# A change to a kernel

A Trainium2 kernel in Tile. Each change is traced through the code before it is run; then its result is given, and at the end why.

## The inputs

From the reference program:

~~~python
kernel_name = 'mk_gnn_preln_d1_gnn_r16_673c24'
~~~

The reference program's inputs, by name, type and shape:

~~~text
x: float32 [1024, 512]
src: int32 [16384]
dst: int32 [16384]
L0_gnn_cond: float32 [16, 256, 512]
L0_gnn_bn_w: float32 [512]
L0_gnn_bn_b: float32 [512]
L0_gnn_gcn_in_w: float32 [512, 512]
L0_gnn_gcn_in_b: float32 [512]
L0_gnn_gcn_out_w: float32 [512, 512]
L0_gnn_gcn_out_b: float32 [512]
L0_gnn_Wq: float32 [4, 512, 512]
L0_gnn_Wk: float32 [4, 512, 512]
L0_gnn_Wv: float32 [4, 512, 512]
L0_gnn_Wo: float32 [4, 512, 512]
L0_gnn_ln2_w: float32 [4, 512]
L0_gnn_ln2_b: float32 [4, 512]
L0_gnn_ln3_w: float32 [4, 512]
L0_gnn_ln3_b: float32 [4, 512]
L0_gnn_geglu_w: float32 [4, 512, 4096]
L0_gnn_geglu_b: float32 [4, 4096]
L0_gnn_ffo_w: float32 [4, 2048, 512]
L0_gnn_ffo_b: float32 [4, 512]
~~~

## The kernel

This version passes the check below. Parts that the changes do not touch are left out, as marked.

~~~python
from contextlib import ExitStack, contextmanager, nullcontext
from itertools import islice
import concourse.bass as bass
import concourse.tile as tile
from concourse import mybir
from concourse.masks import make_identity
from concourse._compat import with_exitstack
F32 = mybir.dt.float32
F16 = mybir.dt.float16
BF16 = mybir.dt.bfloat16
F32R = mybir.dt.float32r
I32 = mybir.dt.int32
U16 = mybir.dt.uint16
# ... lines 14 to 16 left out
P = 128
# ... lines 18 to 49 left out
):
# ... lines 51 to 69 left out
    slots = ctx.enter_context(tc.tile_pool(name="slots", bufs=35))
    work = ctx.enter_context(tc.tile_pool(name="work", bufs=10))
# ... lines 72 to 89 left out
        before = next((i for i in reversed(traced) if i.engine == engine), None)
# ... lines 91 to 112 left out
    def t512(name, dtype=F32):
        return work.tile([P, 512], dtype, tag="t512", name=name)
    def slot(name):
        return slots.tile([P, 2, 512], F32, tag="slot", name=name)
# ... lines 117 to 173 left out
    def scaled(xts, mv, rstd, name, to=None):
        xns = []
        for i, xt in enumerate(xts):
            xn = to[i] if to else t512(f"xn_{name}_{i}")
# ... lines 178 to 211 left out
    def turn_cond(g, by=(0, 1), each=lambda ins: ins):
# ... lines 213 to 223 left out
    def fetch_cond(g):
        if g < NG:
            raw_conds[g] = [t512(f"cond_{g}_{i}") for i in range(2 * MB)]
            for i, ctile in enumerate(raw_conds[g]):
                nc.sync.dma_start(
                    ctile, cond[2 * g + i // MB, (i % MB) * P:(i % MB + 1) * P, :]
                )
# ... lines 231 to 285 left out
    def plain(to, left, c, right, of=range(KC)):
# ... lines 287 to 346 left out
    fetch_cond(0)
    raw_wk = load_w(Wk[0], "wk_0")
    fetch_cond(1)
# ... lines 350 to 359 left out
    at = 0
# ... lines 361 to 422 left out
    (_, load_act, load_pe, load_dve, _), (unsorted,) = nc.values_load_multi_w_load_instructions(total_out, min_val=0,
                                                                   max_val=2 * P)
# ... lines 425 to 501 left out
        for _ in project_steps(*args):
# ... lines 503 to 534 left out
    def count(t):
# ... lines 536 to 558 left out
        for j, when in list(counted.items()):
            if t - when >= 8:
                if j % 2:
                    degrees(j // 2, C[j // 2], t512(f"part_{j // 2}"))
# ... lines 563 to 631 left out
    with ExitStack() as behind:
# ... lines 633 to 640 left out
        for _ in steps:
            pass
        rsqrt(pdeg[:, :NB - 1], "deg", to=root[:, :NB - 1])
        begin("k1", 0, raw_wk, raw_x[0, 1])
        first_v = bank("begun_v0")
        with tc.issue_after(load_dve.ins):
            for j in counted:
                if j % 2:
                    degrees(j // 2, C[j // 2], t512(f"part_{j // 2}"))
                    save_counts(j // 2)
        with tc.issue_after(degrees.last.ins):
            plain(first_v, raw_x[0, 0], 0, raw_wv, range(3))
        value_last = next(i for i in reversed(nc.cur_bb.bb.instructions)
                          if i.engine == mybir.EngineType.PE)
    last = small.tile([P, NB], F32, tag=f"rs_y{NB}", name="last_deg", bufs=4)[:, :1]
    nc.vector.tensor_copy(last, pdeg[:, NB - 1:NB])
    with tc.If(unsorted > 0, label="stray"):
        count_any()
        first = next(i for i in nc.cur_bb.bb.instructions if i.engine == mybir.EngineType.PE)
        tc.add_manual_dep(first, value_last.name, mybir.DependencyInfo(
            mybir.DependencyClass.NoSync, mybir.DependencyReason.DATA))
    plain(first_v, raw_x[0, 0], 0, raw_wv, range(3, KC))
    def of_twelve_bits(rows):
        return [t.bitcast(F32R) for t in rows]
    def aggregate(parts, name, emit):
        for ds in [(0, 1), *((d,) for d in range(2, NB))]:
            pa = [bank(f"agg_{name}_{d}") for d in ds]
            for s in range(NB):
                for d, to in zip(ds, pa):
                    for i, part in enumerate(parts):
                        nc.tensor.matmul(to, counts[d][:, s, :], part[s],
                                         start=(s == 0 and i == 0),
                                         stop=(s == NB - 1 and i == 1))
            for d, to in zip(ds, pa):
                emit(d, to)
    def aggregate_turned(pa, counts, parts, sources, half, stop):
        for k in range(KC):
            for s in sources:
                for i, part in enumerate(parts):
                    nc.tensor.matmul(pa[k], part[s][:, k * P:(k + 1) * P],
                                     counts[s][:, half * 512:(half + 1) * 512],
                                     start=s == 0 and i == 0,
                                     stop=stop and s == sources[-1] and i == 1,
                                     skip_group_check=True)
            yield k
    def add_left_turned(left, rows, pas):
        for d in range(NB):
            nc.sync.dma_start(left.rearrange("p a b -> p (a b)"), left_dram[d])
            c0 = d % 4 * P
            for k in range(KC):
                for part in rows:
                    for s in range(NB):
                        nc.tensor.matmul(pas[d // 4][k][:, c0:c0 + P],
                                         part[s][:, k * P:(k + 1) * P], by_sources(left)[:, s, :],
                                         start=False, stop=False, skip_group_check=True)
    graph.close()
    parts_pool = graph.enter_context(tc.tile_pool(name="parts", bufs=NB))
    high_rows = [parts_pool.tile([P, 512], F32, tag="high", name=f"high_{nb}") for nb in range(NB)]
    parts_in = of_twelve_bits(high_rows), of_twelve_bits(rows_of("hs_low"))
    for nb in range(NB):
        own, hi = hs_in[nb], high_rows[nb]
        nc.scalar.mul(parts_in[0][nb], own, root[:, nb:nb + 1])
        nc.vector.scalar_tensor_tensor(parts_in[1][nb], own, root[:, nb:nb + 1], hi, OP.mult,
                                       OP.subtract)
        if nb == 0:
            nc.scalar.copy(begun["v0"][0][:, 0, :], first_v)
            rsqrt(last, "deg_last", to=root[:, NB - 1:NB])
    def into_h(d, pa):
        nc.vector.scalar_tensor_tensor(h[d], pa, root[:, d:d + 1], h[d], OP.mult, OP.add)
    def acc_tile(name):
        return accs.tile([P, 512], F32, tag="acc", name=name)
    def turn(xn, to_halves, c0, wcol, bcol, name, by=(0, 1), each=lambda ins: ins):
        pt = transposed(xn, name, each)
        for k in range(KC):
            to = to_halves[k // 2][:, k % 2, c0:c0 + P]
            of = pt[:, k * P:(k + 1) * P]
            w, b = cols[:, wcol + k:wcol + k + 1], cols[:, bcol + k:bcol + k + 1]
            if by[k % 2]:
                nc.vector.tensor_scalar(to, of, w, b, OP.mult, OP.add)
            else:
                nc.scalar.activation(to, of, AF.Identity, bias=b, scale=w)
    class Across:
        def __init__(self, t, name):
            self.t, self.name, self.turned = t, name, None
            self.halves = t.bitcast(U16).rearrange("p (c w) -> p w c", w=2)
        def send(self):
            planes, self.turned = (work.tile([P, 2, 512], U16, tag="t512", name=f"{n}_{self.name}")
                                   for n in ("pl", "tu"))
            nc.vector.tensor_copy(planes, self.halves)
            nc.sync.dma_start(self.turned.rearrange("p w (k n) -> p (w k) n", n=P),
                              planes.rearrange("p w c -> p (w c)"), transpose=True)
        def land(self):
            nc.vector.tensor_copy(self.halves, self.turned)
    def scores(l, g, qT, kT):
        c0 = (g % 4) * P
        probs = {}
        banks = [bank(f"sc_{l}_{g}_{u}") for u in range(4)]
        for c2 in range(2):
            for a in range(2):
                for j in range(2):
                    pj = slice(j * DH, (j + 1) * DH)
                    for b in range(2):
                        pin(nc.tensor.matmul(
                            banks[2 * c2 + j][b * NPG:(b + 1) * NPG, a * M:(a + 1) * M],
                            qT[g // 4][c2][pj, a, c0 + b * NPG:c0 + (b + 1) * NPG],
                            kT[c2][pj, a, b * M:(b + 1) * M], start=True, stop=True))
        nmax = {}
        def largest(u):
            if u < 4:
                nmax[u] = small.tile([P, 2], F32, tag="nmax", name=f"nmax_{l}_{g}_{u}")
                nc.vector.tensor_reduce(nmax[u], banks[u].rearrange("p (a m) -> p a m", a=2),
                                        AX.X, OP.max, negate=True)
        largest(0)
        largest(1)
        for u in range(4):
            ps3 = banks[u].rearrange("p (a m) -> p a m", a=2)
            pr = t512(f"pr_{l}_{g}_{u}")
            pr3 = pr.rearrange("p (a m) -> p a m", a=2)
            tot = small.tile([P, 2], F32, tag="tot", name=f"tot_{l}_{g}_{u}")
            for a in range(2):
                nc.scalar.activation(pr3[:, a, :], ps3[:, a, :], AF.Exp,
                                     bias=nmax[u][:, a:a + 1], accum_out=tot[:, a:a + 1])
            inv = small.tile([P, 2], F32, tag="inv", name=f"inv_{l}_{g}_{u}")
            nc.vector.reciprocal(inv, tot)
            largest(u + 2)
            for a in range(2):
                scores.last = nc.vector.tensor_scalar(pr3[:, a, :], pr3[:, a, :], inv[:, a:a + 1],
                                                      None, OP.mult)
            probs[u] = Across(pr, f"{l}_{g}_{u}")
        return probs
    def mix(l, g, probs, v, hooks, each=pin):
        po = bank(f"po_{l}_{g}")
        def weigh(c2, pTs):
            for a in range(2):
                c = 2 * c2 + a
                for b in range(2):
                    for m in range(MB):
                        for j in range(2):
                            n0 = c * P + b * NPG
                            at = (a * MB + m) * P + b * NPG
                            each(nc.tensor.matmul(
                                po[j * DH:(j + 1) * DH, n0:n0 + NPG],
                                v[b][:, m, c * P + j * DH:c * P + (j + 1) * DH],
                                pTs[j][:, at:at + NPG],
                                start=(m == 0), stop=(m == MB - 1)))
        turned = [], []
        for u in range(4):
            pT = probs[u].t
            if probs[u].turned is None:
                pt, pT = transposed(pT, f"pr_{l}_{g}_{u}", each), t512(f"pT_{l}_{g}_{u}")
                if u % 2:
                    nc.vector.tensor_copy(pT, pt)
                else:
                    nc.scalar.copy(pT, pt)
            turned[u // 2].append(pT)
        for hook in hooks:
            hook()
        for c2, pTs in enumerate(turned):
            weigh(c2, pTs)
        parts = high, low, third = [t512(f"o{n}_{l}_{g}") for n in "hls"]
        mix.last = nc.scalar.mul(twelve_bits(high), po, INWARD * TINY)
        def rest():
            nc.vector.scalar_tensor_tensor(twelve_bits(low), high, -1.0 / TINY, po, OP.mult, OP.add)
            mix.last = nc.vector.tensor_tensor(twelve_bits(third), high, low, OP.subtract)
            return parts
        return rest
    def attn_out(l, g, left, right, each=lambda ins: ins):
        y, x = bank(f"oy_{l}_{g}"), bank(f"ox_{l}_{g}")
        for which, to in enumerate((y, y, x)):
            for c in range(HP):
                each(nc.tensor.matmul(to, twelve_bits(left[which])[:, c * P:(c + 1) * P],
                                      twelve_bits(right[which][c]),
                                      start=c == 0 and which != 1, stop=c == HP - 1 and which != 0,
                                      skip_group_check=True))
            if which == 1:
                nc.vector.scalar_tensor_tensor(h[g], y, 1.0 + TINY, h[g], OP.mult, OP.add)
# ... lines 817 to 923 left out
    def halves(l, half, weights, right, f):
        def of_column(c):
            cv = l * 2 * DFF // P + c
            gate = t512(f"gg_{l}_{half}_{c}")
# ... lines 928 to 942 left out
    def right_beside(name, x, h, s):
        low = slot(f"gl_{name}")
        nc.scalar.mul(h.bitcast(F32R), x, INWARD / TINY)
        less = [t512(f"gt_{name}_{k}") for k in range(2)]
# ... lines 947 to 959 left out
        for at in range(0, x.shape[-1], 512):
# ... lines 961 to 965 left out
    class Chunk:
        def __init__(self, l, r, c):
            self.n, self.c = f"{l}_{r}_{c}", c
            self.cv = l * 2 * DFF // P + r * KC + c
            self.x = [flat(slot(f"gxa_{self.n}")), t512(f"gxb_{self.n}")]
# ... lines 971 to 985 left out
        def split_steps(self, low, t):
            if low:
                last = three_halves(f"gs2_{self.n}")
                all_to = [[t512(f"g{n}b_{self.n}") for n in "hls"],
# ... lines 990 to 1080 left out
    class StagedChunk(Chunk):
# ... lines 1082 to 1092 left out
        def load_rest(self):
            short = [t512(f"gb{i}_{self.n}") for i in range(3)]
# ... lines 1095 to 1100 left out
    class Gated:
# ... lines 1102 to 1107 left out
        def store(self, c, halves=range(2)):
            for s in halves:
# ... lines 1110 to 1216 left out
    def scaled_by_act(blocks, mv, root, name):
# ... lines 1218 to 1221 left out
        def scale(*which):
            for i in which or range(n):
                nb = blocks[i]
                xns[nb] = t512(f"xn_{name}_{nb}")
# ... lines 1226 to 1239 left out
    def turn_first(l, blocks, by=((0, 1),)):
# ... lines 1241 to 1254 left out
    def load_counts():
        again = [t.bitcast(F32R).rearrange("p a b -> p (a b)") for t in slots_of(NB, "ce")]
        for to, of in zip(again, c_dram):
            nc.gpsimd.dma_start(to, of.rearrange("p d n -> p (d n)"))
        nc.sync.dma_start(dinv_dram.rearrange("n p -> p n"), dinv)
        row = [t512(f"dinv_{half}") for half in range(2)]
# ... lines 1261 to 1287 left out
    for l in range(L):
# ... lines 1289 to 1348 left out
        else:
# ... lines 1350 to 1358 left out
            fetch_cond(2)
# ... lines 1360 to 1375 left out
                if blocks:
                    of = [h[nb] for nb in blocks]
                    name = f"ln3_{l}_{blocks[0]}"
                    xns.update(zip(blocks, scaled(of, *moments(of, name), name)))
        def ln3_turn(nb, by=(0, 1), each=lambda ins: ins):
            turn(xns.pop(nb), ln3T[nb // 4], nb % 4 * P, LN3W + l * KC, LN3B + l * KC,
                 f"ln3_{l}_{nb}", by, each)
        def ln3_sums(t, *blocks, third=nc.gpsimd):
            at = slice(blocks[0] % 4 * P, (blocks[-1] % 4 + 1) * P)
            b11, b12, b21, b22 = (ln3T[i][k][:, :, at] for k in range(2) for i in range(2))
            s0, s1, s2 = (x[:, :, at] for x in ln3S)
            t.tensor_tensor(s0, b12, b11, OP.subtract)
            t.tensor_tensor(s1, b22, s0, OP.subtract)
            third.tensor_tensor(s2, b21, s1, OP.subtract)
        def ln3_last_sum(t, *blocks):
            at = slice(blocks[0] % 4 * P, (blocks[-1] % 4 + 1) * P)
            b12, b22 = (ln3T[1][k][:, :, at] for k in range(2))
            t.tensor_tensor(b12, b22, b12, OP.subtract)
        if l == 0:
            nc.vector.tensor_tensor(x_shift, x_mean.rearrange(
                "p a (b c) -> p (a b) c", c=2)[:, :, 0], x_root, OP.mult)
            nc.vector.tensor_scalar(x_shift, x_shift, -1.0, None, OP.mult)
        fetched = {}
        def fetch_x(nb):
            if not fetched:
                fetched["bias"] = three_halves(f"bias_out_{l}")[:, :D]
                with waiting_for(scores.last, mybir.EngineType.SP):
                    load_row(gcn_out_b, 0, "bias_out", fetched["bias"])
            fetched[nb] = acc_tile(f"x_again_{nb}")
            nc.sync.dma_start(fetched[nb], x[nb * P:(nb + 1) * P, :])
        def base_of(nb):
            xt, bias_out, xn = fetched.pop(nb), fetched["bias"], acc_tile(f"again_{nb}")
            nc.scalar.activation(xn, xt, AF.Relu, bias=x_shift[:, nb:nb + 1],
                                 scale=x_root[:, nb:nb + 1])
            nc.vector.tensor_tensor(xt, xt, bias_out, OP.add)
            nc.vector.tensor_tensor(xt, xt, xn, OP.add)
            nc.sync.dma_start(base_dram[nb], xt)
        ffb = []
        def add_bias(t, *blocks):
            if not ffb:
                with waiting_for(scores.last, mybir.EngineType.SP):
                    ffb.append(load_row(ffo_b, l * D, f"ffb_{l}"))
            for nb in blocks:
                t.tensor_tensor(h[nb], h[nb], ffb[0], OP.add)
        mv_kept = mv_first[0]
        def scale_kept():
            root = deviations(mv_kept, f"ln3_{l}_0")
            scaled_by_act(range(4), mv_kept, root, f"ln3_{l}")()
        def nothing():
            pass
        ends = []
        staging = staged(l)
        for g in range(NG - 2):
            if not g:
                probs = scores(l, g, qT, kTs.pop(g))
                for u in range(4):
                    probs[u].send()
            wo_flow = out_parts(l, wo) if not g else iter(())
            wo = next(wo_flow, wo)
            if g in (1, 2):
                fetch_x(2 * l + g - 1)
            k = keys(l, g + 1, wk, 1 if l == 0 and g == 0 else 0)
            for i, u in enumerate(k):
                u.begin()
                if not i:
                    for end in ends:
                        end()
                if i > 1:
                    k[i - 2].end()
                if not g and i < 3:
                    probs[i].land()
                    if i == 2:
                        probs[3].land()
                if i % 2 and g > 2:
                    next(staging)
                next(wo_flow, None)
            k[-2].end()
            for _ in wo_flow:
                pass
            if l:
                load_parts(l, g + 2)
            v = values(l, g + 1, wv)
            oT = mix(l, g, probs, vs.pop(g), (k[-1].end, v[0].begin))
            probs = scores(l, g + 1, qT, kTs.pop(g + 1))
            with tc.issue_after(scores.last.ins):
                oT = oT()
                for u in range(4):
                    probs[u].send()
            if g in (1, 2):
                with tc.issue_after(scores.last.ins), \
                        waiting_for(scores.last, mybir.EngineType.Activation):
                    base_of(2 * l + g - 1)
            if l == 0:
                fetch_cond(g + 3)
                split_cond(g + 2, None if g else scores.last)
            v[1].begin()
            v[0].end()
            if g > 1:
                next(staging, None)
            v[2].begin()
            v[1].end()
            pieces = attn_out(l, g, oT, wo, pin)
            next(pieces)
            if g in (3, 5):
                moments_into(mv_kept[:, 2 * (g - 3):2 * (g - 1)], [h[g - 3], h[g - 2]],
                             f"ln3_{l}_{g - 3}")
            v[3].begin()
            for u in range(2):
                probs[u].land()
            next(pieces)
            v[2].end()
            next(pieces, None)
            for u in range(2, 4):
                probs[u].land()
            ends = [v[3].end]
            if g == NG - 3:
                scale_kept()
            if l == 0 and g + 3 < NG:
                turn_cond(g + 3, each=pin)
            if 1 < g < NG - 3:
                next(staging)
            if g == NG - 3:
                add_bias(nc.vector, *range(4))
        assert next(staging, None) is None
        g = NG - 2
        last = l == L - 1
        f_first = Gated(l, 0)
        Chunk.rights = {}
        chunks = [(r, c) for r in range(1, R) for c in range(KC)]
        ready = []
        def load():
            if chunks:
                ready.append(Chunk(l, *chunks.pop(0)))
        def sum_chunk(n):
            if n < len(ready):
                ready[n].sums()
        def begin_split(n, low, t=nc.gpsimd):
            flow = ready[n].split_steps(low, t) if n < len(ready) else iter(())
            next(flow, None)
            return flow
        rights = {}
        def split_right(i, x, at=None, pool=False):
            if i not in rights:
                rights[i] = slots_of(3, f"gr_{l}_{i}")
            h, low, third = rights[i]
            pieces = [slice(0, 2)] if at else [slice(0, 1), slice(1, 2)]
            at = at or slice(0, 512)
            nc.scalar.mul(twelve_bits(h)[:, :, at], x[:, :, at], INWARD / TINY)
            for k in pieces:
                nc.vector.scalar_tensor_tensor(twelve_bits(low)[:, k, at], x[:, k, at], 1.0 / TINY,
                                               h[:, k, at], OP.mult, OP.subtract)
            yield
            for k in pieces:
                if pool:
                    more = t512(f"gt_{l}_{i}_{k.start}")[:, None, :]
                    nc.scalar.mul(more, h[:, k, at], TINY)
                    nc.gpsimd.tensor_tensor(twelve_bits(third)[:, k, at], low[:, k, at], more,
                                            OP.subtract)
                else:
                    nc.vector.scalar_tensor_tensor(twelve_bits(third)[:, k, at], h[:, k, at], -TINY,
                                                   low[:, k, at], OP.mult, OP.add)
        def split_early(i):
            for _ in split_right(i, ln3T[0][i]):
                pass
        def split_late(at):
            flows = [split_right(i, x, at) for i, x in late]
            for _ in range(2):
                for flow in flows:
                    next(flow, None)
        take_ln3()
        weights = HalfWeights(l)
        with in_order(mybir.EngineType.DVE):
            k = keys(l, g + 1, wk)
            k[0].begin()
            for end in ends:
                end()
            ln3_turn(0, (1, 1), pin)
# ... lines 1553 to 1582 left out
        half_0 = halves(l, 0, weights, [rights[i] for i in (0, 1)], f_first)
        half_1 = halves(l, 1, weights, [rights.setdefault(i, slots_of(3, f"gr_{l}_{i}"))
# ... lines 1585 to 1665 left out
        for _ in range(2):
# ... lines 1667 to 1679 left out
        before, short = None, iter(())
# ... lines 1681 to 1737 left out
        for _ in range(2):
            next(first_unit)
        for _ in before:
# ... lines 1741 to 1811 left out
    turned = [[[], [], []] for _ in range(2)]
    def split_turned(half, i):
        for part, t in zip(turned[half], left_parts(aT[half][i:i + 1], f"at_{half}_{i}")):
# ... lines 1815 to 1820 left out
    for nb in range(NB):
        of, at = turned[nb // 4], slice(nb % 4 * P, (nb % 4 + 1) * P)
# ... lines 1823 to 1863 left out
~~~

## The check

Each version is built for the chip and then run in the instruction-level simulator with its race detector on. The run must end, and the outputs must be finite and agree with the reference within bounds. A version can fail by a data race, a semaphore race, a deadlock, NaN or inf, wrong values, a read of memory that it has not written, or a refusal by the build. The simulator fills memory that was never written with NaN and refuses most reads of bytes that still belong to an earlier tile. Tile gives a tile its slot at its first write; tiles of one tag take their slots in the order in which the code first writes them, while other ready work may be reordered; a deadlock over slots is found when the kernel is built. The race detector takes semaphore waits and drains, with what follows from them, as order. Queue order serves between TensorE's matmuls and transposes, except in the row-tile case below; on another engine it does not order a compute instruction's write after an earlier compute instruction's read, whatever the distance. It also counts as data races, when nothing orders them, two engines on one PSUM bank and 32-partition quadrant, reads included; two matmuls from different row tiles of one tiling mode into one bank and quadrant; and two Pool instructions in which different Q7 cores both read or both write the same 16 partitions, the cores being counted from each operand's start partition. A wait on an engine's compute instruction covers its earlier compute instructions. Most reads of SBUF or PSUM bytes last written under another tensor's name are refused, padding included.

## Change 1, to the kernel above

~~~diff
--- before.py
+++ after.py
@@ -1456,6 +1456,8 @@
                 load_parts(l, g + 2)
             v = values(l, g + 1, wv)
             oT = mix(l, g, probs, vs.pop(g), (k[-1].end, v[0].begin))
+            if l == 0:
+                fetch_cond(g + 3)
             probs = scores(l, g + 1, qT, kTs.pop(g + 1))
             with tc.issue_after(scores.last.ins):
                 oT = oT()
@@ -1466,7 +1468,6 @@
                         waiting_for(scores.last, mybir.EngineType.Activation):
                     base_of(2 * l + g - 1)
             if l == 0:
-                fetch_cond(g + 3)
                 split_cond(g + 2, None if g else scores.last)
             v[1].begin()
             v[0].end()
~~~

### Trace

1. The diff, hunk by hunk.
 - Hunk 1 adds `if l == 0: fetch_cond(g + 3)` between `oT = mix(...)` and `probs = scores(l, g + 1, ...)`. It touches `raw_conds[g + 3]`, tag "t512" of pool `work` (`bufs=10`), and DMAs issued by SP.
 - Hunk 2 deletes the same call after the sends, before `split_cond(g + 2, ...)`. No bank, shape or semaphore changes.

2. Sizes. `banks[u].rearrange("p (a m) -> p a m", a=2)` and the `pr` view, also `a=2`, over 512 columns give M = 256, so with P = 128, MB = 2. `raw_conds[g] = [t512(...) for i in range(2 * MB)]` is therefore four tiles of one slot each. `g in (3, 5)` together with `g == NG - 3` agrees with NG = 8. In any case the guard `if g < NG` lets the fetch run at g=0, where group 3 is fetched.

3. Operands of the moved DMA. Source rows `cond[2 * g + i // MB, ...]` and destination `ctile` are unchanged, from DRAM to SBUF on an SP queue. Each tile is still written before `turn_cond(g + 3, each=pin)`. Is any read left without its writer? No: the fetch moves earlier, so the writer still precedes its reader. This closes.

4. The order of first writes under "t512" from `mix` on, before the change: `high` (1), four `pr` from `scores` (5), `low` and `third` in `rest()` (7), then `planes`/`turned` of the four sends, then four cond tiles. At the moment `third` is written, seven of these tiles are live, so it fits. The sends ask for more slots than remain, but by then `third` exists: `attn_out` can read all three parts and free three slots, and `land` frees the `turned` tiles.

5. The order after the change: `high` (1), cond 0..3 (5), `pr` 0..3 (9), `low` (10), `third` (11). Tiles of one tag get slots in code order of first write, so `third` cannot overtake the cond tiles or `pr`. Question: can any of the ten earlier tiles be released before `third` is written?

6. `high` and `low`: `nc.vector.tensor_tensor(twelve_bits(third), high, low, OP.subtract)` reads both, so neither can be released before `third` has its slot. Both also feed `attn_out`.

7. `pr` 0..3: `Across(pr, ...)` keeps each as `self.t`. `send` reads it, `land` writes it back through `self.halves`, and the next trip's `mix` reads it in `weigh` as `pT = probs[u].t`. `turned`, which `land` needs, is itself a "t512" tile first written after `third`. So no `pr` can be released first.

8. Cond 0..3: the printed consumer is `turn_cond(g + 3, each=pin)` near the end of the trip, after `pieces = attn_out(l, g, oT, wo, pin)` has been walked. `split_cond(g + 2, ...)` concerns the previous group. The bodies of `pin` and `turn_cond` are left out; by its use, `pin` holds TensorE instructions in traced order. In `attn_out` the pass `which == 2` multiplies `twelve_bits(left[which])`, which is `third`, and is pinned. The pinned transposes of cond then come after a matmul that needs `third`.

9. The cycle at g=0: `third` needs a slot; cond's slots wait for the pinned transposes; these wait for the matmul on `third`. `pr` waits for `turned` and the next `mix`, both behind `third`. `high` and `low` wait for `third` itself. All ten slots are held by exactly these tiles, even if every older "t512" tile has been released.

10. Could reordering escape it? The scheduler may advance other ready work, but no ready work frees one of the ten. An escape would need the transposes of cond to run ahead of the pinned `attn_out` matmuls, against the `pin` argument. Also, `oT = oT()` stands under `tc.issue_after(scores.last.ins)`, which ties `low` and `third` behind `scores.last`, the last of the `tensor_scalar` instructions on `pr` in `scores`, on VectorE and so does not let them go earlier.

11. Remaining places: for g=1..4 the same count recurs; from g=5 on the fetch does nothing under `g < NG`. No PSUM bank or new engine pairing arises, and the generated waits cover slot reuse by the DMA, so no race shows.

12. Weighing: the slot cycle is met while Tile schedules the first trip with l=0, before any simulation. The one uncertainty is the unseen body of `pin`. The forecast is a deadlock over "t512" slots found when the kernel is built.

Verdict before the run: it deadlocks (chance of passing: 7 in 100).

### Result

The version deadlocked.

~~~text
DeadlockException: Deadlock detected!
Tile os_0_0_6155 (needed by I-6226, InstTensorTensor from kernel.py::804) is waiting for a slot of tag 't512' of pool 'work' (bufs=10); all of that tag's slots are held by cond_3_0_6157, cond_3_1_6158, cond_3_2_6159, cond_3_3_6160, oh_0_0_6153, ol_0_0_6154, pr_0_1_0_6189, pr_0_1_1_6199, pr_0_1_2_6209, pr_0_1_3_6217.
If the tiles on a line above must be live at the same time, raise bufs= for their tag or give some of them another tag.
  line 1861, in kernel: with _tile.TileContext(nc) as tc:
~~~

## Trying a fix

Steps 5 to 9 found this fault: kernel.py::804 writes `os_0_0_6155`, the `third` of step 6, while `oh_0_0_6153`, `ol_0_0_6154`, four `cond_3_*` and four `pr_0_1_*` hold all `bufs=10`. Fetching only two cond tiles early brings `third` to nine; the other two return to the later place.

~~~diff
--- before.py
+++ after.py
@@ -222,8 +222,11 @@
         raw_x[0, g] = t
     raw_conds, raw_x = {}, {}
-    def fetch_cond(g):
+    def fetch_cond(g, start=0, stop=None):
         if g < NG:
-            raw_conds[g] = [t512(f"cond_{g}_{i}") for i in range(2 * MB)]
-            for i, ctile in enumerate(raw_conds[g]):
+            if not start:
+                raw_conds[g] = []
+            for i in range(2 * MB)[start:stop]:
+                ctile = t512(f"cond_{g}_{i}")
+                raw_conds[g].append(ctile)
                 nc.sync.dma_start(
                     ctile, cond[2 * g + i // MB, (i % MB) * P:(i % MB + 1) * P, :]
@@ -1458,5 +1461,5 @@
             oT = mix(l, g, probs, vs.pop(g), (k[-1].end, v[0].begin))
             if l == 0:
-                fetch_cond(g + 3)
+                fetch_cond(g + 3, 0, MB)
             probs = scores(l, g + 1, qT, kTs.pop(g + 1))
             with tc.issue_after(scores.last.ins):
@@ -1469,4 +1472,5 @@
                     base_of(2 * l + g - 1)
             if l == 0:
+                fetch_cond(g + 3, MB)
                 split_cond(g + 2, None if g else scores.last)
             v[1].begin()
~~~

From `high` to `third` the count is 1 + 2 + 4 + 2 = 9 of ten slots. The sends then wait for `attn_out` to release its parts, and nothing printed in `attn_out` needs the sends. After the late fetch the live tiles are as in the passing version. The risk is two older t512 tiles kept across a later trip, likely only through left-out staging code; no space is added. Chance of passing: 83 in 100.

The patched version passed the check.

The run confirms the pass: with two cond tiles early, `third` is ninth of ten and the build finds an order; nothing was run on a chip. The patch cures the fault for the check and adds no wait by hand. It gives up half of the change: the second pair of cond tiles is again first written after the sends. The run does not show which slots the staging of later trips holds, at whose left-out lines the forecast guessed.

## Why change 1 failed

The rule that decides the case comes from the stated check: tiles of one tag are first written in code order. A later tile of the tag can therefore get a slot only if the tiles written before it leave one free or one of them is released without it. Before the change, `fetch_cond(g + 3)` stood after `oT()` and the sends, so only `high`, four `pr` and `low` of this run of tiles preceded `third`.

On a chip. The build stops while the instructions are being ordered, so no program exists and nothing reaches a chip.

The trace in hindsight. Step 5 decided the result by putting `third` eleventh, and steps 6 to 9 closed the releases. Step 8 rested on the left-out bodies of `pin` and `turn_cond`, and step 10 leaned on the same argument. The result settles that the cond tiles are not released before `third`, and that no older t512 tile is among the holders; it does not show which edge holds cond. Step 11's repeat for g=1 to 4 was not reached with four early tiles, because the build stops on the tile of g=0. The patched version builds through those trips with two.

To carry over. When a prefetch into a shared tag moves ahead of other first writes, recount the tag's tiles in code order up to each later one, and ask whether any earlier holder can be freed without it.
